# A change to a kernel

A Trainium2 kernel in raw Bass. Each change is traced through the code before it is run; then its result is given, and at the end why.

## The inputs

From the reference program:

~~~python
kernel_name = 'mk_seq_preln_d1_jaxref_r8_56d71a'
_drawn_inputs = setup_inputs
def setup_inputs(seed: int=0):
    np.random.seed(seed)
    _w = jnp.asarray
    def _L0_attn_setup():
        import math
        import jax, jax.numpy as jnp
        import numpy as np
        B, T, H = (2, 256, 128)
        NH, WINDOW = (16, 32)
        HD = H // NH
        key = jax.random.key(seed)
        ks = jax.random.split(key, 4)
        x = jax.random.normal(ks[0], (B, T, H), dtype=jnp.float32)
        W_qkv = jax.random.normal(ks[1], (H, 3 * H), dtype=jnp.float32) * (1.0 / math.sqrt(H))
        b_qkv = jnp.zeros((3 * H,), dtype=jnp.float32)
        W_out = jax.random.normal(ks[2], (H, H), dtype=jnp.float32) * (1.0 / math.sqrt(H))
        b_out = jnp.zeros((H,), dtype=jnp.float32)
        return {'x': x, 'W_qkv': W_qkv, 'b_qkv': b_qkv, 'W_out': W_out, 'b_out': b_out}
    _L0_attn_in = _L0_attn_setup()
    def _L0_ffn_setup():
        import jax, jax.numpy as jnp
        import numpy as np
        DIM = 128
        HID = 512
        E = 8
        TOPK = 2
        ALPHA = 2.0
        B, T = (1, 256)
        DOWN_SCALE = 0.01
        key = jax.random.key(seed)
        ks = jax.random.split(key, 8)
        s = 1.0 / np.sqrt(DIM)
        sh = 1.0 / np.sqrt(HID)
        return {'x': jax.random.normal(ks[0], (B, T, DIM), jnp.float32), 'w_router': jax.random.uniform(ks[1], (DIM, E), jnp.float32, -s, s), 'w_up': jax.random.uniform(ks[2], (E - 1, DIM, HID), jnp.float32, -s, s), 'w_gate': jax.random.uniform(ks[3], (E - 1, DIM, HID), jnp.float32, -s, s), 'w_down': jax.random.normal(ks[4], (E - 1, HID, DIM), jnp.float32) * DOWN_SCALE, 'ws_up': jax.random.uniform(ks[5], (DIM, HID), jnp.float32, -s, s), 'ws_gate': jax.random.uniform(ks[6], (DIM, HID), jnp.float32, -s, s), 'ws_down': jax.random.normal(ks[7], (HID, DIM), jnp.float32) * DOWN_SCALE}
    _L0_ffn_in = _L0_ffn_setup()
    _d = {'L0_attn_x': _L0_attn_in['x'], 'L0_attn_W_qkv': _L0_attn_in['W_qkv'], 'L0_attn_b_qkv': _L0_attn_in['b_qkv'], 'L0_attn_W_out': _L0_attn_in['W_out'], 'L0_attn_b_out': _L0_attn_in['b_out'], 'L0_ffn_w_router': _L0_ffn_in['w_router'], 'L0_ffn_w_up': _L0_ffn_in['w_up'], 'L0_ffn_w_gate': _L0_ffn_in['w_gate'], 'L0_ffn_w_down': _L0_ffn_in['w_down'], 'L0_ffn_ws_up': _L0_ffn_in['ws_up'], 'L0_ffn_ws_gate': _L0_ffn_in['ws_gate'], 'L0_ffn_ws_down': _L0_ffn_in['ws_down']}
    _x0 = _d['L0_attn_x']
    _d['L0_attn_x'] = jax.random.normal(jax.random.fold_in(jax.random.key(seed), 1), (8, 512, 128), dtype=_x0.dtype)
    del _x0
    return _d
def setup_inputs(seed=0):
    import zlib
    import numpy as np
    out = dict(_drawn_inputs(seed))
    spreads = {'L0_attn_b_qkv': (0.0, 0.1), 'L0_attn_b_out': (0.0, 0.1)}
    factors = {'L0_ffn_w_router': 3.015,
     'L0_ffn_w_up': 2.869,
     'L0_ffn_w_gate': 2.977,
     'L0_ffn_w_down': 2.875}
    for name, (base, spread) in spreads.items():
        noise = np.random.default_rng([zlib.crc32(name.encode()), seed]).standard_normal(out[name].shape)
        drawn = base * np.exp(spread * noise) if base else spread * noise
        out[name] = jnp.asarray(drawn.astype(out[name].dtype))
    for name, factor in factors.items():
        out[name] = (out[name] * factor).astype(out[name].dtype)
    return out
~~~

## The kernel

This version passes the check below. Parts that the changes do not touch are left out, as marked.

~~~python
import itertools
import math
from contextlib import ExitStack
import concourse.bass as bass
from concourse import mybir
def windowed_attention_top1_moe_kernel(
    nc, x, w_qkv, b_qkv, w_out, b_out, w_router, w_up, w_gate, w_down, ws_up, ws_gate, ws_down, out
):
    f32, f32r, bf16 = mybir.dt.float32, mybir.dt.float32r, mybir.dt.bfloat16
    i32, u32 = mybir.dt.int32, mybir.dt.uint32
    ALU = mybir.AluOpType
    ACT = mybir.ActivationFunctionType
    AX = mybir.AxisListType
    B, T, D = x.shape
    P = 128
    NH, HD, WIN = 16, 8, 32
    BLK = 32
    NJ = P // BLK
    KEYS = 2 * BLK
    HPG = BLK // HD
    NG = NH // HPG
    TPB = T // P
    NT = B * TPB
    TPP = 2
    PPB = TPB // TPP
    NP = B * PPB
    HALVES = 2
    GPH = NG // HALVES
    HPB = TPP * HPG
    E = w_router.shape[1]
    NE = E - 1
    HID = w_up.shape[2]
    NC = HID // P
    SHARED = NE
    MT = (NT * P - NE) // P + NE
    TO_TILE = 1.5 * 2.0**23 * P
    GATE, TOKEN = D, D + 1
    ROW = D + 4
    LATE = 2
    WARM = 128
    FILL = 10
# ... lines 42 to 47 stand in the diff
    SCALE = 1.0 / math.sqrt(HD)
    VW = HD + 1
    ctx = ExitStack()
    with ctx:
        place = {}
        def sb(name, shape, dt=f32):
            place[name] = nc.sbuf_base
            return ctx.enter_context(nc.sbuf_tensor(name, shape, dt))
        def sb_over(old, name, shape, dt=f32):
            return nc.alloc_sbuf_tensor_at(name, shape, dt, offset=place[old])
        def sem(name):
            return ctx.enter_context(nc.semaphore(name))
        wqkv_sb = sb("wqkv_sb", [P, 3 * D])
        bqkv_sb = sb("bqkv_sb", [P, 3])
        wout_sb = sb("wout_sb", [P, D])
        bout_sb = sb("bout_sb", [1, D])
        wr_sb = sb("wr_sb", [P, BLK])
        up_sb = sb("up_sb", [P, E, HID])
        gate_sb = sb("gate_sb", [P, E, HID])
        down_sb = sb("down_sb", [P, E, NC * D])
        ones = sb("ones", [P, NT * E])
        ident = sb("ident", [P, P])
        ident_h = sb("ident_h", [P, P], bf16)
        ones_h = sb("ones_h", [P, P], bf16)
        before_h = sb("before_h", [P, P], bf16)
        block_mask = sb("block_mask", [P, KEYS], bf16)
        mask_h = sb("mask_h", [P, HPB, KEYS], bf16)
        edge_h = sb("edge_h", [P, HPG, KEYS], bf16)
        pick_h = sb("pick_h", [P, NJ, BLK], bf16)
        minus_ident = sb("minus_ident", [P, P], f32r)
        bqk_sb = sb("bqk_sb", [P, 2])
        wqk_sb = sb("wqk_sb", [P, 2, D])
        by_dim = sb("by_dim", [P, P])
# ... lines 81 to 83 left out
        attn_bias = sb("attn_bias", [P, 1, D])
        rows = sb("rows", [P, NT, 2, ROW])
        x_all = rows[:, :, 1, 0:D]
# ... lines 87 to 97 left out
        xn = xn_base[:, 0 : TPB * D].rearrange("p (k d) -> p k d", d=D)
# ... lines 99 to 108 left out
        rden = sb("rden", [P, TPP, NH])
        On = sb("On", [P, TPP, D])
        OT = sb("OT", [P, TPP, D])
        proj = sb("proj", [P, TPP, D])
# ... lines 113 to 152 left out
        y = sb_over("xnT", "y", [P, RING, D])
# ... lines 154 to 159 left out
        psS = ctx.enter_context(nc.psum_tensor("psS", [P, 2, 1024], f32))
        psG = psS[:, :, :].rearrange("p a (g c) -> p (a g) c", c=512)
        psO = ctx.enter_context(nc.psum_tensor("psO", [P, 2, 512], f32))
        psA = ctx.enter_context(nc.psum_tensor("psA", [P, 512], f32))
        psB = ctx.enter_context(nc.psum_tensor("psB", [P, 512], f32))
        OPC = 256
        y_bank = (psB, psA, psO[:, 0, :], psO[:, 1, :])
# ... lines 167 to 182 left out
        norm_done, xt_done, xnT_ready = sem("norm_done"), sem("xt_done"), sem("xnT_ready")
        q_done, k_done, v_done = sem("q_done"), sem("k_done"), sem("v_done")
        q_ready, k_ready, v_ready = sem("q_ready"), sem("k_ready"), sem("v_ready")
# ... lines 186 to 190 left out
        op_done, proj_ready = sem("op_done"), sem("proj_ready")
        xb_done, res_done, st2_done = sem("xb_done"), sem("res_done"), sem("st2_done")
        wr_in, shared_in, experts_in = sem("wr_in"), [sem(f"shared_in{n}") for n in range(3)], [
            sem(f"experts_in{n}") for n in range(3)
        ]
        pads_written, pad_ready, rows_turned = sem("pads_written"), sem("pad_ready"), sem("rows_turned")
        xn2T_ready, logits_done = sem("xn2T_ready"), sem("logits_done")
        wide_logits_done, logitsT_ready = sem("wide_logits_done"), sem("logitsT_ready")
        logit_d_ready, logit_e_ready = sem("logit_d_ready"), sem("logit_e_ready")
        chosen_ready, counted, gates_ready, pos_ready = (
            sem("chosen_ready"), sem("counted"), sem("gates_ready"), sem("pos_ready"),
        )
        tile_at_ready = sem("tile_at_ready")
        weights_split, rstd_ready = sem("weights_split"), sem("rstd_ready")
        rows_by_pool, rows_by_act, rows_by_dve = sem("rows_by_pool"), sem("rows_by_act"), sem("rows_by_dve")
        ln2_step, norm2_ready, first_hi_ready, first_lo_ready = (
            sem("ln2_step"), sem("norm2_ready"), sem("first_hi_ready"), sem("first_lo_ready"),
        )
        aggregated, last_rstd = sem("aggregated"), sem("last_rstd")
        xn2T_hi_ready, xn2T_lo_ready = sem("xn2T_hi_ready"), sem("xn2T_lo_ready")
        x_scattered, base_scattered = sem("x_scattered"), sem("base_scattered")
        g_done, u_done, silu_done, h_done, down_done, base_done = (
            sem("g_done"), sem("u_done"), sem("silu_done"), sem("h_done"), sem("down_done"), sem("base_done"),
        )
        xs_in = [sem(f"xs_in{r}") for r in range(RING)]
        base_in = [sem(f"base_in{r}") for r in range(RING)]
        written = [sem(f"written{r}") for r in range(RING)]
        xT_ready = sem("xT_ready")
        eg_done, eu_done, esilu_done = sem("eg_done"), sem("eu_done"), sem("esilu_done")
        eh_done, w_taken = sem("eh_done"), sem("w_taken")
        ey_done, y_ready = sem("ey_done"), sem("y_ready")
        def loads(i, r):
            q = r % RING
# ... lines 224 to 230 stand in the diff
        after = {}
        @block.sync
        def _(sp):
            for b in range(B):
                sp.dma_start(x_all[:, b * TPB : (b + 1) * TPB, :], x_rows[:, b * TPB : (b + 1) * TPB, :]).then_inc(
                    x_in[b], 16
                )
            sp.dma_start(wr_sb[:, 0:E], w_router).then_inc(wr_in, 16)
            sp.dma_start(up_sb[:, SHARED, :], ws_up).then_inc(shared_in[0], 16)
            sp.dma_start(gate_sb[:, SHARED, :], ws_gate).then_inc(shared_in[1], 16)
            sp.dma_start(
                down_sb[:, SHARED, :].rearrange("p (c d) -> p c d", d=D), ws_down.rearrange("(c p) d -> p c d", p=P)
            ).then_inc(shared_in[2], 16)
            def spread_values(n):
                if n == 0:
                    sp.wait_ge(first_v_ready, 1)
                    sp.wait_ge(VD_even_zero, 2)
                else:
                    sp.wait_ge(v_ready, n)
                if n == 1:
                    sp.wait_ge(VD_odd_zero, 1)
                if n >= 2:
                    sp.wait_ge(pv_done, TPB * (n - 1))
                wide, from_v, done = VD[n % 2], V[:, n % 2, :, :, :], v_in[n % 2]
                for j in range(NJ):
                    r = slice(j * BLK, (j + 1) * BLK)
                    sp.dma_start(wide[r, :, 1, j, :, :], from_v[r, :, :, :]).then_inc(done, 16)
                    if j > 0:
                        sp.dma_start(wide[r, :, 0, j, :, :], from_v[(j - 1) * BLK : j * BLK, :, :, :]).then_inc(done, 16)
                sp.dma_start(wide[0:BLK, 1:, 0, 0, :, :], from_v[P - BLK :, 0 : TPB - 1, :, :]).then_inc(done, 16)
            def load_down(e):
                sp.dma_start(
                    down_sb[:, e, :].rearrange("p (c d) -> p c d", d=D), w_down[e, :, :].rearrange("(c p) d -> p c d", p=P)
                ).then_inc(experts_in[2], 16)
            def spread_keys(n):
                sp.wait_ge(k_ready, n + 1)
                if n == 1:
                    sp.wait_ge(zeros_ready, 3)
                else:
                    sp.wait_ge(s_done, HALVES * PPB * (n - 1))
# ... lines 271 to 311 left out
        def _(pool):
# ... lines 313 to 368 left out
            def moments(lo, hi, seen, count):
# ... lines 370 to 377 left out
                then(
                    pool.tensor_tensor(ln_a[:, t], ln_a[:, t], ln_a[:, t], ALU.mult),
                    pool.tensor_scalar(mean[:, t], mean[:, t], -0.5, 0.0, ALU.mult, ALU.add),
                    pool.tensor_scalar(ln_ve[:, t], ln_ve[:, t], 1.0 / D, EPS, ALU.mult, ALU.add),
# ... lines 382 to 403 left out
            def add_bias(n):
# ... lines 405 to 408 left out
                pool.tensor_tensor(xb, xb, attn_bias[:, :, :].to_broadcast([P, TPB, D]), ALU.add).then_inc(xb_done, 1)
            def residual(p):
                pool.wait_ge(proj_ready, p + 1)
                pool.wait_ge(xb_done, p // PPB + 1)
                xp = x_all[:, p * TPP : (p + 1) * TPP, :]
# ... lines 414 to 434 left out
            def normalise_rows(b, group):
                pool.wait_ge(norm2_ready, group)
                for g in range(b * TPB, (b + 1) * TPB):
                    last = pool.tensor_scalar(
                        rows[:, g, 0, 0:D], x_all[:, g, :], rstd[:, g : g + 1], ln_b[:, g : g + 1],
# ... lines 440 to 451 left out
            def make_pads():
                for odd in range(2):
                    pool.wait_ge(v_in[odd], 16 * 2 * NJ * B // 2)
# ... lines 455 to 457 left out
            EARLY, SPLITS = 5 * PPB, PPB
            for p in range(EARLY):
                b, h = divmod(p, PPB)
# ... lines 461 to 463 left out
                if p == 0:
# ... lines 465 to 471 left out
                    make(pool.memset(rows[:, :, 0, D:], 0.0))
# ... lines 473 to 502 left out
            residual(NP - 2)
# ... lines 504 to 512 left out
            last_deviations(0, TPP)
            last_deviations(TPP, TPB)
# ... lines 515 to 530 left out
            for g in range(NT):
                if g >= (B - 1) * TPB:
                    pool.wait_ge(base_done, g - (B - 1) * (TPB - 1) + 1)
                elif g % TPB == 0:
# ... lines 535 to 552 left out
        def _(act):
# ... lines 554 to 566 left out
            for t in range(2):
                nc.scalar.copy(
                    wqk_sb[:, t, :].rearrange("p (t g d h) -> p t g d h", t=1, g=NG, d=HD),
                    wqkv_sb[:, t * D : (t + 1) * D].rearrange(in_dims, t=1, g=NG, d=HD),
                ).then_inc(wqk_ready, 1)
            act.dma_start(gate_sb[:, 0:NE, :], w_gate.rearrange("e p h -> p e h")).then_inc(experts_in[1], 16)
            def normalise_first():
                act.wait_ge(shift_ready, 1)
                for k in range(TPP):
# ... lines 576 to 579 left out
            def evict_xnT(n, first=False):
                act.wait_ge(xt_done, n + 1)
                if not first:
                    act.wait_ge(v_done, n)
                    act.wait_ge(k_done, n)
                nc.scalar.copy(xnT[:, :], psA[:, :]).then_inc(xnT_ready, 1)
            def evict_q(n, odd, first=False):
                act.wait_ge(q_done, n + 1)
                if not first:
                    act.wait_ge(s_done, HALVES * PPB * (n - 1))
                nc.scalar.activation(
                    Qx[:, odd, :], psA[:, :], ACT.Identity, bias=bqk_sb[:, 0:1], scale=1.0
                ).then_inc(q_ready, 1)
            def evict_k(n, odd):
                act.wait_ge(k_done, n + 1)
                if n > 0:
                    if n > 1:
                        act.wait_ge(k_in, 16 * HPG * (n - 1))
                    nc.scalar.activation(
                        K[:, :], psB[:, :], ACT.Identity, bias=bqk_sb[:, 1:2], scale=1.0
                    ).then_inc(k_ready, 1)
                    return
                for h in range(HPG):
                    last = nc.scalar.activation(
                        Kx[:, odd, h, BLK : BLK + T // 2], psB[:, 0 : T // 2], ACT.Identity, bias=bk_of[:, h : h + 1], scale=head_of[:, h : h + 1]
                    )
                last.then_inc(k_ready, 1)
            def evict_v(n, odd):
                act.wait_ge(v_done, n + 1)
                if n >= 2:
                    act.wait_ge(v_in[odd], 16 * 2 * NJ * (n // 2))
                nc.scalar.copy(
                    V[:, odd, :, :, 0:HD], psB[:, :].rearrange("k (t h d) -> k t h d", t=TPB, d=HD)
                ).then_inc(v_ready, 1)
            def exponentials(p, half):
                act.wait_ge(shifted, p * HALVES + half + 1)
                if p > 0:
                    act.wait_ge(pt_done, (p - 1) * HALVES + half + 1)
                nc.scalar.activation(Pr[:, half, :], psS[:, half, :], ACT.Exp, scale=SCALE).then_inc(exp_done, 1)
            def evict_proj(p):
                act.wait_ge(op_done, p + 1)
                if p > 0:
                    act.wait_ge(res_done, p)
                nc.scalar.copy(proj[:, :, :], projected(p)).then_inc(proj_ready, 1)
            act.wait_ge(bqk_mm, 1)
            nc.scalar.copy(bqk_sb[:, :], psB[:, 0:2]).then_inc(bqk_ready, 1)
            normalise_first()
            evict_xnT(0, first=True)
            act.wait_ge(bqk_ready, 1)
            act.wait_ge(bk_of_ready, 1)
            evict_k(0, 0)
            evict_q(0, 0, first=True)
            def normalise_rows(b, group):
                act.wait_ge(norm2_ready, group)
                for g in range(b * TPB, (b + 1) * TPB):
                    last = nc.scalar.activation(
                        rows[:, g, 0, 0:D], x_all[:, g, :], ACT.Identity, bias=ln_b[:, g : g + 1], scale=rstd[:, g : g + 1]
                    )
                last.then_inc(rows_by_act, 1)
            def turned_batch(b):
                act.wait_ge(rows_turned, b + 1)
                act.wait_ge(s_done, HALVES * ((B - 1) * PPB if b < 4 else NP))
                bank = psO[:, 1, :] if b == B - 1 else psA[:, :]
                nc.scalar.copy(xn2T[:, b * T : (b + 1) * T], bank).then_inc(xn2T_ready, 1)
            def high_part(b):
                act.wait_ge(xn2T_ready, b + 1)
                act.wait_ge(pv_done, NT)
                nc.scalar.copy(xn2T_hi[:, b * T : (b + 1) * T], xn2T[:, b * T : (b + 1) * T]).then_inc(xn2T_hi_ready, 1)
# ... lines 648 to 666 stand in the diff
                pair(p)
            normalise_rows(3, 1)
            pair(NP - 3)
            normalise_rows(4, 1)
            turned_batch(0)
            turned_batch(1)
            pair(NP - 2)
            turned_batch(2)
            turned_batch(3)
            pair(NP - 1)
            turned_batch(4)
            def evict_logits(part):
                act.wait_ge(wide_logits_done, part + 1)
                if part > 0:
                    act.wait_ge(logits_done, part)
                nc.scalar.copy(logitsT[:, :], psB[:, :]).then_inc(logitsT_ready, 1)
            evict_logits(0)
            def shared_silu(b, c, first=False):
                act.wait_ge(g_done, b * NC + (c + 1))
                if c >= 2 or not first:
                    act.wait_ge(h_done, b * NC + (c - 1))
                else:
                    act.wait_ge(pv_done, NT)
                nc.scalar.activation(sg[:, c % 2, :], psS[:, c % 2, 512:], ACT.Silu).then_inc(silu_done, 1)
            shared_silu(0, 0, first=True)
            normalise_rows(6, 2)
            shared_silu(0, 1, first=True)
            turned_batch(5)
            high_part(1)
            shared_silu(0, 2)
            turned_batch(6)
            shared_silu(0, 3)
# ... lines 699 to 741 left out
        def _(dve):
# ... lines 743 to 774 left out
            for k in range(TPP, TPB):
# ... lines 776 to 789 left out
            nc.vector.tensor_copy(attn_bias[:, 0, :], psO[:, 1, 0:D]).then_inc(bias_ready, 1)
# ... lines 791 to 804 left out
            def turn_probs(p, half):
                dve.wait_ge(exp_done, p * HALVES + half + 1)
                if p > 0:
                    dve.wait_ge(pv_done, p * TPP)
                nc.vector.transpose(PT[:, half, :], Pr[:, half, :]).then_inc(pt_done, 1)
            def heads_sums(p):
                dve.wait_ge(pv_done, (p + 1) * TPP)
                o = psO[:, :, 0 : NH * VW].rearrange("q t (s v) -> q t s v", v=VW)
                nc.vector.reciprocal(rden[:, :, :], o[:, :, :, HD]).then_inc(rden_done, 1)
            def divide_heads(p):
                dve.wait_ge(rden_done, p + 1)
                for t in range(TPP):
                    o = psO[:, t, 0 : NH * VW].rearrange("q (h j v) -> q h j v", j=NJ, v=VW)
                    r = rden[:, t, :].rearrange("q (h j) -> q h j", j=NJ)
                    last = nc.vector.tensor_tensor(
                        On[:, t, :].rearrange("q (j h d) -> q h j d", j=NJ, d=HD), o[:, :, :, 0:HD],
                        r.unsqueeze(3).to_broadcast([P, NH // NJ, NJ, HD]), ALU.mult,
                    )
                last.then_inc(on_done, 1)
            def turn_heads(p):
                dve.wait_ge(on_done, p + 1)
                if p > 0:
                    dve.wait_ge(op_done, p)
                nc.vector.transpose(
                    OT[:, :, :].rearrange("q t d -> q (t d)"), On[:, :, :].rearrange("q t d -> q (t d)")
                ).then_inc(ot_done, 1)
            def moments(g):
                nc.vector.bn_stats(stats[:, g, :], x_all[:, g, :]).then_inc(st2_done, 1)
            def output(p):
                heads_sums(p)
                divide_heads(p)
                turn_heads(p)
            def moments_after(p):
                dve.wait_ge(res_done, p + 1)
                for g in range(p * TPP, (p + 1) * TPP):
                    moments(g)
# ... lines 841 to 848 stand in the diff
                    input_stats(3, stats1_done)
                turn_probs(p, 0)
# ... lines 851 to 856 stand in the diff
            def aggregate(k):
                dve.wait_ge(st2_done, (B - 1) * TPB + k + 1)
                nc.vector.bn_aggr(last_mv[:, k, :], stats[:, (B - 1) * TPB + k, :]).then_inc(aggregated, 1)
            def last_residual():
                dve.wait_ge(op_done, NP)
                dve.wait_ge(xb_done, B)
                x_last = x_all[:, NT - TPP :, :]
                nc.vector.tensor_tensor(x_last, x_last, psO[:, :, OPC : OPC + D], ALU.add).then_inc(res_done, 1)
                dve.wait_ge(res_done, NP)
                for g in range(NT - TPP, NT):
                    moments(g)
            def normalise_last(lo, hi, n):
                dve.wait_ge(aggregated, hi)
                dve.wait_ge(last_rstd, n)
                for k in range(lo, hi):
                    g = (B - 1) * TPB + k
                    last = nc.vector.tensor_scalar(
                        rows[:, g, 0, 0:D], x_all[:, g, :], last_mv[:, k, 0:1], rstd[:, g : g + 1],
                        ALU.subtract, ALU.mult,
                    )
                if hi == TPB:
                    last.then_inc(rows_by_dve, 1)
            def low_parts(b):
                dve.wait_ge(xn2T_hi_ready, b)
                dve.wait_ge(wide_logits_done, 1 if b < 4 else 2)
                t = slice(b * T, (b + 1) * T)
                nc.vector.tensor_tensor(xn2T_lo[:, t], xn2T[:, t], xn2T_hi[:, t].bitcast(f32), ALU.subtract).then_inc(
                    xn2T_lo_ready, 1
                )
            def shared_hidden(b, c, first=False):
                dve.wait_ge(u_done, b * NC + (c + 1))
                dve.wait_ge(silu_done, b * NC + (c + 1))
                if not first:
                    dve.wait_ge(down_done, b)
                nc.vector.tensor_tensor(hT[:, c, :], psS[:, c % 2, 0:512], sg[:, c % 2, :], ALU.mult).then_inc(h_done, 1)
            def shared_residual(b):
                dve.wait_ge(down_done, b + 1)
                xb = x_all[:, bass.ds(b * TPB, TPB), :]
                nc.vector.tensor_tensor(
                    xb, xb, psO[:, 1, :].rearrange("p (k d) -> p k d", d=D), ALU.add
# ... lines 897 to 899 left out
            def find_largest(part):
                t = slice(part * NT // 2, (part + 1) * NT // 2)
                dve.wait_ge(logits_done, part + 1)
                logits = psB[:, :].rearrange("p (k b e) -> p b k e", b=NJ, e=BLK)[:, :, :, 0:E]
# ... lines 904 to 931 left out
            in_tile = psB[:, 0 : NE * NT]
# ... lines 933 to 949 left out
            def place_in_choices():
                within = psA[:, 0 : NE * NT].rearrange("p (e g) -> p e g", e=NE)
# ... lines 952 to 982 left out
            shared_hidden(0, 0, first=True)
# ... lines 984 to 987 left out
            shared_hidden(0, 1, first=True)
            normalise_last(0, TPP, 1)
            normalise_last(TPP, TPB, 2)
            shared_hidden(0, 2, first=True)
            find_largest(0)
            low_parts(1)
            shared_hidden(0, 3, first=True)
# ... lines 995 to 1040 left out
                nc.vector.tensor_tensor(hs[:, r % 2, :], psS[:, r % 2, 0:512], sg[:, r % 2, :], ALU.mult).then_inc(
                    eh_done, 1
                )
            def expert_output(s, r):
                q = r % RING
                dve.wait_ge(ey_done, s + 1)
                dve.wait_ge(base_in[q], loads(s, r))
                if r >= RING:
                    dve.wait_ge(written[q], loads(s, r) - 16)
                nc.vector.scalar_tensor_tensor(
                    out=y[:, q, :], in0=y_bank[r % len(y_bank)][:, 0:D], scalar=base[:, q, GATE : GATE + 1], in1=base[:, q, 0:D],
                    op0=ALU.mult, op1=ALU.add,
                ).then_inc(y_ready, 1)
            expert_hidden(0, 0)
            for k in range(TPB):
                xk = x_all[:, (B - 1) * TPB + k, :]
                dve.wait_ge(down_done, B - 1 + (k + 1))
                nc.vector.tensor_tensor(xk, xk, psO[:, k % 2, 0:D], ALU.add).then_inc(base_done, 1)
            expert_x(2, 2)
            for s in range(1, MT):
                expert_hidden(s, s)
                if s + 2 < MT:
                    expert_x(s + 2, s + 2)
                if s >= LAG:
                    expert_output(s - LAG, s - LAG)
            for s in range(MT - LAG, MT):
                expert_output(s, s)
        @block.tensor
        def _(pe):
            mm = nc.tensor.matmul
            def turn_x(n, first=False):
                if first:
                    pe.wait_ge(first_normed, 1)
# ... lines 1074 to 1084 stand in the diff
                if n == 0:
                    mm(psB[:, 0 : T // 2], wqk_sb[:, 1, :], xnT[:, 0 : T // 2], start=True, stop=True)
                    mm(psO[:, 0, 0 : T // 2], wqk_sb[:, 1, :], xnT[:, T // 2 :], start=True, stop=True).then_inc(k_done, 1)
# ... lines 1088 to 1100 stand in the diff
                    last = mm(bank[:, w], xnT[:, w], wqkv_sb[:, 2 * D :], start=True, stop=True)
                last.then_inc(v_done, 1)
            def scores(p, groups=range(NG)):
                b, h = divmod(p, PPB)
                if h == 0 and groups.start == 0:
                    pe.wait_ge(q_ready, b + 1)
                    if b == 0:
                        pe.wait_ge(k_ready, 1)
                        pe.wait_ge(first_k_ready, 1)
                    else:
                        pe.wait_ge(k_in, 16 * HPG * b)
                if p > 0:
                    pe.wait_ge(exp_done, p * HALVES)
                for g in groups:
                    r = slice(g * BLK, (g + 1) * BLK)
                    mm(psG[:, g, :], pick_h[r, :, :], mask_h[r, :, :], start=True, stop=False, skip_group_check=True)
                for g in groups if h == 0 else ():
                    r = slice(g * BLK, (g + 1) * BLK)
                    mm(
                        psG[0:BLK, g, 0 : HPG * KEYS], pick_h[r, 0, :], edge_h[r, :, :],
                        start=False, stop=False, skip_group_check=True,
                    )
                for t in range(TPP):
                    for j in range(NJ):
                        at = (h * TPP + t) * P + j * BLK
                        for g in groups:
                            r = slice(g * BLK, (g + 1) * BLK)
                            last = mm(
                                psG[j * BLK : (j + 1) * BLK, g, t * HPG * KEYS : (t + 1) * HPG * KEYS],
                                Qx[r, b % 2, at : at + BLK], Kx[r, b % 2, :, at : at + KEYS],
                                start=False, stop=True, skip_group_check=True,
                            )
                last.then_inc(s_done, len(groups) // GPH)
            def shift_scores(p, half):
                pe.wait_ge(max_done, p * HALVES + half + 1)
                for n in range(GPH):
                    m = row_max[:, half, n * HPB : (n + 1) * HPB]
                    last = mm(
                        psG[:, half * GPH + n, :], minus_ident[:, :],
                        m.unsqueeze(2).to_broadcast([P, HPB, KEYS]), start=False, stop=True, skip_group_check=True,
                    )
                last.then_inc(shifted, 1)
            def weigh_values(p, t):
                b, half = divmod(p, PPB)
                if t == 0:
                    pe.wait_ge(pt_done, (p + 1) * HALVES)
                    if p > 0:
                        pe.wait_ge(on_done, p)
                    if p > NP - 3:
                        pe.wait_ge(proj_ready, p)
                    pe.wait_ge(v_in[b % 2], 16 * 2 * NJ * (b // 2 + 1))
                for hh in range(HPG):
                    for c in range(2):
                        for g in range(NG):
                            at = (((g % GPH) * TPP + t) * HPG + hh) * KEYS + c * BLK
                            last = mm(
                                psO[g * BLK : (g + 1) * BLK, t, hh * NJ * VW : (hh + 1) * NJ * VW],
                                PT[:, g // GPH, at : at + BLK], VD[b % 2][:, half * TPP + t, c, :, g * HPG + hh, :],
                                start=(c == 0), stop=(c == 1),
                            )
# ... lines 1161 to 1172 stand in the diff
            def keep_warm(bank, n):
                for _ in range(n):
                    mm(bank, ones_h[:, :], ones_h[:, :], start=True, stop=True)
            pe.wait_ge(filled, after["ones_h"])
            keep_warm(psS[:, 0, 0:P], WARM // 2)
            pe.wait_ge(filled, after["ident"])
            pe.wait_ge(bqkv_in, 16)
            pe.wait_ge(by_dim_ready, 1)
            mm(psB[:, 0:2], by_dim[:, :], bqkv_sb[:, 0:2], start=True, stop=True).then_inc(bqk_mm, 1)
            keep_warm(psS[:, 0, 0:P], 3 * WARM // 8)
            turn_x(0, first=True)
            pe.wait_ge(wqkv_in, 16)
            pe.wait_ge(wqk_ready, 2)
            pe.wait_ge(bv_wide_ready, 1)
            pe.wait_ge(wout_in, 16)
            pe.wait_ge(bout_in, 16)
            mm(psO[:, 1, 0:D], bv_wide[:, :], wout_sb[:, :], start=True, stop=False)
            mm(psO[:, 1, 0:D], ones[0:1, 0:P], bout_sb[0:1, :], start=False, stop=True).then_inc(bias_mm, 1)
            pe.wait_ge(bqk_ready, 1)
            keys(0)
            queries(0)
            pe.wait_ge(bias_ready, 1)
            values(0)
            pe.wait_ge(filled, after["masks"])
            pe.wait_ge(zeros_ready, 1)
            scores(0, range(GPH))
            scores(0, range(GPH, NG))
# ... lines 1200 to 1205 stand in the diff
                    pe.wait_ge(res_done, NP)
                if b in (0, 1, 2, 5):
                    pe.wait_ge(rows_by_pool, (0, 1, 2, 5).index(b) + 1)
                elif b < B - 1:
                    pe.wait_ge(rows_by_act, (3, 4, 6).index(b) + 1)
                else:
                    pe.wait_ge(rows_by_dve, 1)
                for k in range(TPB):
                    w = slice(k * P, (k + 1) * P)
                    bank = psO[:, 1, w] if b == B - 1 else psA[:, w]
                    last = nc.tensor.transpose(bank, rows[:, b * TPB + k, 0, 0:D], ident[:, :])
                last.then_inc(rows_turned, 1)
            def route(part):
                if part == 0:
                    pe.wait_ge(wr_in, 16)
                    pe.wait_ge(filled, after["ones_h"])
                    pe.wait_ge(v_ready, B - 1)
                    pe.wait_ge(proj_ready, NP - 3)
                else:
                    pe.wait_ge(logit_d_ready, 1)
                pe.wait_ge(xn2T_ready, (part + 1) * NJ)
                for j in range(NJ):
                    b = part * NJ + j
                    last = mm(
                        psB[j * BLK : (j + 1) * BLK, :], wr_sb[:, :], xn2T[:, b * T : (b + 1) * T], start=True, stop=True
                    )
                last.then_inc(wide_logits_done, 1)
            def turn_logits(part):
                pe.wait_ge(logitsT_ready, part + 1)
                for k in range(TPB):
                    w = slice(k * P, (k + 1) * P)
                    last = nc.tensor.transpose(psB[:, w], logitsT[:, w], ident[:, :])
                last.then_inc(logits_done, 1)
            def rank_tokens():
# ... lines 1240 to 1243 left out
                mm(psA[:, 0 : NE * NT], before_h[:, :], ch, start=True, stop=True)
                mm(psB[:, 0 : NE * NT], ones_h[:, :], ch, start=True, stop=True).then_inc(counted, 1)
            def shared_products(b, c, which, first, lower):
                t, w = bass.ds(b * T, T), slice(c * P, (c + 1) * P)
                if which == "gate":
                    bank, hi, lo, done = psS[:, c % 2, 512:], gate_hi[:, w], gate_lo[:, w], g_done
                else:
                    bank, hi, lo, done = psS[:, c % 2, 0:512], up_hi[:, w], up_lo[:, w], u_done
                mm(bank, lo, xn2T_hi[:, t], start=True, stop=False)
                mm(bank, hi, first_lo[:, :] if first or lower else xn2T_lo[:, t], start=False, stop=False)
                mm(bank, hi, xn2T_hi[:, t], start=False, stop=True).then_inc(done, 1)
            def shared_gate(b, c, first=False, lower=False):
                if c >= 2 or not first:
                    pe.wait_ge(h_done, b * NC + (c - 1))
                else:
                    pe.wait_ge(exp_done, NT - 1 + c)
                if c == 0 and first:
                    pe.wait_ge(first_lo_ready, 1)
                elif c == 0:
                    pe.wait_ge(xn2T_lo_ready, b)
                shared_products(b, c, "gate", first, lower)
            def shared_up(b, c, first=False, lower=False):
                shared_gate(b, c, first, lower)
                shared_products(b, c, "up", first, lower)
            def shared_down(b, first=False):
                pe.wait_ge(h_done, b * NC + NC)
                if first:
                    pe.wait_ge(xn2T_ready, B)
                else:
                    pe.wait_ge(base_done, b)
                for k in range(TPB):
                    if k == TPB // 2 and first:
                        turn_logits(1)
                    for c in range(NC):
                        last = mm(
                            psO[:, 1, k * D : (k + 1) * D], hT[:, c, k * P : (k + 1) * P],
                            down_sb[:, SHARED, c * D : (c + 1) * D], start=(c == 0), stop=(c == NC - 1),
                        )
                last.then_inc(down_done, 1)
# ... lines 1283 to 1316 stand in the diff
            shared_gate(0, 0, first=True)
            for t in range(TPP):
                weigh_values(NP - 1, t)
            shared_products(0, 0, "up", True, False)
            shared_gate(0, 1, first=True)
            project(NP - 1)
            shared_products(0, 1, "up", True, False)
            turn_rows(5)
            turn_logits(0)
            shared_up(0, 2, lower=True)
            turn_rows(6)
            shared_up(0, 3, lower=True)
            turn_rows(7)
            shared_up(1, 0)
            route(1)
            shared_down(0, first=True)
            shared_up(1, 1)
            shared_up(1, 2)
            rank_tokens()
            shared_up(1, 3)
            for b in range(2, B - 1):
                shared_up(b, 0)
                shared_down(b - 1)
                for c in range(1, NC):
                    shared_up(b, c)
            shared_up(B - 1, 0)
            shared_down(B - 2)
            for c in range(1, NC - 1):
                shared_up(B - 1, c)
            down_flat = down_sb[:, :, :].rearrange("p e h -> p (e h)")
            def weights_of(i):
                _, starts = nc.values_load_multi_w_load_instructions(
# ... lines 1349 to 1370 left out
            def expert_down(s, r, start):
# ... lines 1372 to 1374 left out
                elif r >= 2:
                    pe.wait_ge(base_done, B - 1 + TPB)
                for c in range(NC):
                    last = mm(
                        y_bank[r % len(y_bank)][:, 0:D], hs[:, r % 2, c * P : (c + 1) * P], down_flat[:, bass.ds(start + c * D, D)],
# ... lines 1380 to 1385 left out
            for k in range(TPB):
                pe.wait_ge(base_done, B - 1 + max(k - 1, 0))
                for c in range(NC):
                    last = mm(
                        psO[:, k % 2, 0:D], hT[:, c, k * P : (k + 1) * P], down_sb[:, SHARED, c * D : (c + 1) * D],
# ... lines 1391 to 1419 left out
~~~

## The check

Each version is built for the chip and then run in the instruction-level simulator with its race detector on. The run must end, and the outputs must be finite and agree with the reference within bounds. A version can fail by a data race, a semaphore race, a deadlock, NaN or inf, wrong values, a read of memory that it has not written, or a refusal by the build. The simulator fills memory that was never written with NaN and refuses most reads of bytes that still belong to an earlier tile.

## Change 1, to the kernel above

~~~diff
--- before.py
+++ after.py
@@ -42,6 +42,7 @@
     PADS = 4
     RING = 4
     TAKEN = 3
+    LATER = 12
     NOBODY = 2 * NT * P
     ALPHA, EPS = 2.0, 1e-5
     MASKED = -1e30
@@ -224,7 +225,8 @@
             return 16 * (i // RING + 1) if isinstance(i, int) else i * (16 // RING) + (16 - (16 // RING) * q)
         def projected(p):
             if p < NP - 3:
-                return psB[:, 0 : TPP * D].rearrange("p (t d) -> p t d", d=D)
+                bank = psA if p < NP - 4 else psB
+                return bank[:, 0 : TPP * D].rearrange("p (t d) -> p t d", d=D)
             return psO[:, :, OPC : OPC + D]
         x_rows = x.rearrange("b (k p) d -> p (b k) d", p=P)
         block = ctx.enter_context(nc.Block(no_gpsimd_drain=True))
@@ -648,19 +650,20 @@
             def pair(p):
                 b, h = divmod(p, PPB)
                 n, odd = b + 1, (b + 1) % 2
+                if n < B and h == 1:
+                    evict_q(n, odd, first=n < 2)
+                elif n < B and p > 0:
+                    evict_xnT(n)
+                exponentials(p, 0)
+                if p == 0:
+                    evict_xnT(n)
+                exponentials(p, 1)
                 if 2 <= p < NP - 1:
                     evict_proj(p - 2)
-                exponentials(p, 0)
-                if p in (0, 2):
-                    evict_xnT(n)
-                exponentials(p, 1)
                 if n < B and h == 0:
                     evict_k(n, odd)
-                    evict_q(n, odd, first=n < 2)
                 elif n < B:
                     evict_v(n, odd)
-                    if n + 1 < B and n > 1:
-                        evict_xnT(n + 1)
                 if p >= NP - 2:
                     evict_proj(p - 1)
             for p in range(NP - 3):
@@ -841,8 +844,8 @@
             for p in range(NP):
                 find_max(p, 0)
                 find_max(p, 1)
-                if 1 < p < NP - 1:
-                    moments_after(p - 2)
+                if 2 < p < LATER:
+                    moments_after(p - 3)
                 if p > 0:
                     output(p - 1)
                 else:
@@ -851,6 +854,8 @@
                 turn_probs(p, 1)
                 if p + 4 < B:
                     input_stats(p + 4, stats1_done)
+                if LATER - 1 <= p < NP - 1:
+                    moments_after(p - 2)
                 if p >= NP - 2:
                     moments_after(p - 1)
             output(NP - 1)
@@ -1074,11 +1079,15 @@
                 pe.wait_ge(norm_done, n + 1)
                 if not first:
                     pe.wait_ge(q_ready, n)
+                if n > 2:
+                    pe.wait_ge(proj_ready, (n - 1) * PPB - 2)
                 for k in range(TPB):
                     last = nc.tensor.transpose(psA[:, k * P : (k + 1) * P], xn[:, k, :], ident[:, :])
                 last.then_inc(xt_done, 1)
             def queries(n):
                 pe.wait_ge(xnT_ready, n + 1)
+                if n > 1:
+                    pe.wait_ge(proj_ready, n * PPB - 3)
                 mm(psA[:, :], wqk_sb[:, 0, :], xnT[:, :], start=True, stop=True).then_inc(q_done, 1)
             def keys(n):
                 pe.wait_ge(xnT_ready, n + 1)
@@ -1088,13 +1097,10 @@
                     return
                 if n >= 2:
                     pe.wait_ge(v_ready, n - 1)
-                    pe.wait_ge(proj_ready, n * PPB - 3)
                 mm(psB[:, :], wqk_sb[:, 1, :], xnT[:, :], start=True, stop=True).then_inc(k_done, 1)
             def values(n):
                 if n > 0:
                     pe.wait_ge(k_ready, n + 1)
-                if n > 1:
-                    pe.wait_ge(proj_ready, n * PPB - 2)
                 bank = psO[:, 1, :] if n == 0 else psB[:, :]
                 for k in range(TPB):
                     w = slice(k * P, (k + 1) * P)
@@ -1161,12 +1167,14 @@
                 last.then_inc(pv_done, 1)
             def project(p):
                 pe.wait_ge(ot_done, p + 1)
-                if p < NP - 3:
-                    b, h = divmod(p + 1, PPB)
+                if p < NP - 4:
+                    b, h = divmod(p + 2, PPB)
                     if h == 0:
-                        pe.wait_ge(k_ready, b + 2)
+                        pe.wait_ge(xnT_ready, b + 2)
                     else:
-                        pe.wait_ge(v_ready, b + 1)
+                        pe.wait_ge(q_ready, b + 2)
+                elif p == NP - 4:
+                    pe.wait_ge(v_ready, B - 1)
                 for t in range(TPP):
                     last = mm(projected(p)[:, t, :], OT[:, t, :], wout_sb[:, :], start=True, stop=True)
                 last.then_inc(op_done, 1)
@@ -1200,6 +1208,7 @@
             def turn_rows(b):
                 if b == 0:
                     pe.wait_ge(q_ready, B)
+                    pe.wait_ge(proj_ready, NP - 4)
                 elif b < B - 1:
                     pe.wait_ge(xn2T_ready, b)
                 else:
@@ -1283,34 +1292,32 @@
             for p in range(NP):
                 b, h = divmod(p, PPB)
                 n = b + 1
+                if p > 0:
+                    weigh_values(p - 1, 0)
+                if p == 0:
+                    shift_scores(p, 0)
+                if n == B:
+                    turn_rows(2 * h + 1)
+                elif h == 0:
+                    turn_x(n)
+                else:
+                    queries(n)
+                if p > 0:
+                    shift_scores(p, 0)
+                    weigh_values(p - 1, 1)
+                shift_scores(p, 1)
                 if 2 <= p < NP - 1:
                     project(p - 2)
-                if n == B:
-                    turn_rows(2 * h + 1)
-                if p > 0:
-                    weigh_values(p - 1, 0)
-                shift_scores(p, 0)
-                if p in (0, 2):
-                    turn_x(n)
-                if p > 0:
-                    weigh_values(p - 1, 1)
-                shift_scores(p, 1)
                 if n < B and h == 0:
                     keys(n)
                 elif n < B:
                     values(n)
                 if p >= NP - 3:
                     turn_rows(2 * (p - NP + 3))
-                elif h == 1 and p > 1:
-                    turn_x(n + 1)
-                elif h == 0 and p > 0:
-                    queries(n)
                 if p >= NP - 2:
                     project(p - 1)
                 if p + 1 < NP:
                     scores(p + 1)
-                if p == 0:
-                    queries(n)
             route(0)
             pe.wait_ge(weights_split, 4)
             pe.wait_ge(shared_in[2], 16)
~~~

### Trace

Constants: B=8, TPB=4, NT=32, TPP=2, PPB=2, NP=16, HALVES=2, GPH=2, HPG=4.

1. Hunks in order.
- `LATER = 12` is a new Python constant.
- `projected`: projections 0..11 move from psB to psA columns 0:256. Projection 12 stays in psB, and 13..15 in psO.
- ACT `pair`: `evict_q` or `evict_xnT` moves ahead of the exponentials, and `evict_proj(p-2)` after them. `evict_xnT(n+1)` at odd p goes.
- DVE: `moments_after` lags by 3 for p=3..11 and by 2 for p=11..14.
- PE `turn_x` and `queries` gain proj_ready waits; `keys` and `values` lose theirs.
- `project` waits on xnT_ready or q_ready, or on v_ready for p=12.
- `turn_rows(0)` gains proj_ready 12.
- PE main loop: weigh, turn/queries, shift, weigh, shift, project, keys/values, scores.

2. Coverage. On PE, turn_x(n) runs at p=2n-2 (n=1..7 at p=0,2,..12) and queries(n) at p=2n-1 (1..13). keys(n) is at even p and values(n) at odd p. On ACT, evict_xnT(1) is at p=0 between the exponentials, evict_xnT(n) at p=2n-2, evict_q(n) at p=2n-1, evict_k at even p and evict_v at odd p. Each runs once and in matching order. Moments: p=3..11 gives 0..8, p=11..14 gives 9..12, and `if p >= NP - 2` gives 13 and 14. `last_residual` does 15. All 16 pairs are counted once and in order, so the st2_done thresholds keep their meaning.

3. psA, first trips. turn_x(1) at p=0 waits q_ready 1, so evict_q(0) has read psA. evict_xnT(1) raises xnT_ready to 2. queries(1) at p=1 waits `xnT_ready, n + 1` = 2. turn_x(2) at p=2 waits q_ready 2. project(0) at p=2 takes divmod(2,2)=(1,0) and waits xnT_ready 3, so the transposes are out of psA. queries(2) at p=3 waits proj_ready 2*2-3=1, which is evict_proj(0). project(1) takes (1,1) and waits q_ready 3, which is evict_q(2).

4. psA, a middle trip, n=5. turn_x(5) at p=8 waits q_ready 5 and proj_ready 4*2-2=6, which covers projections 0..5; project(5) ran at p=7. project(6) at p=8 waits xnT_ready 6. queries(5) at p=9 waits proj_ready 7, and project(7) waits q_ready 6. Every change of owner of the bank has a wait on the reader's completion. The n=2 gap in `if n > 2` is harmless, since no projection exists before p=2.

5. psA, last trips. project(10) at p=12 waits xnT_ready 8, and queries(7) at p=13 waits proj_ready 11. project(11) waits q_ready 8. turn_rows(0) at the end of p=13 writes psA; its new `pe.wait_ge(proj_ready, NP - 4)` is 12, meaning evict_proj(11) has read the bank. No overlap.

6. psB with waits removed. keys(n) needs the previous values evicted: `v_ready, n - 1`. Batch 0 raises first_v_ready, as `spread_values` shows, so v_ready n-1 covers values(n-1). values(n) waits k_ready n+1. keys(1) follows xnT_ready 2 and scores(0), which waited k_ready 1 and first_k_ready. The removed proj_ready waits guarded projections no longer in psB. project(12) at p=14 waits v_ready 7, the eviction of values(7). route(0) waits proj_ready 13, which is evict_proj(12). Closed.

7. Can xnT be overwritten while still read? evict_xnT(n) waits v_done n and k_done n. queries(n-1) is covered because turn_x(n), whose xt_done is awaited, waited q_ready n. Nothing is left open.

8. Does the new order deadlock PE, ACT and DVE? ACT at p blocks first on turn_x or queries, which PE issues after weigh_values(p-1,0). That needs pt_done 2p, from exponentials at ACT p-1 and turn_probs at DVE p-1, plus on_done p-1, also DVE p-1. All precede. The q wait at p=3 needs proj_ready 1, issued by ACT at p=2. No cycle there.

9. Does moving project behind shift_scores(p,1) block DVE? output(p-1) calls turn_heads(p-1), which waits op_done p-1, that is project(p-2) at PE p. Before that project PE needs max_done for (p,1), and both find_max calls precede output on DVE. It also needs ot_done p-1 from DVE p-1, and an eviction ACT issues at the head of p. exponentials(p,·) need only pt_done of p-1. The chain moves.

10. DVE moments. At p=3 it waits res_done 1: residual(0) follows evict_proj(0) at ACT p=2. At p=11 moments_after(9), behind turn_probs, needs evict_proj(9) at ACT 11 and project(9) at PE 11. The latter waits q_ready 7, evict_q(6) at the head of ACT 11. None waits on DVE beyond p=11's turn_probs. At p=14 pairs 12 and 13 need evict_proj(12) and evict_proj(13), both in ACT pair(14). project(13) waits ot_done 14 from output(13), done earlier in DVE 14.

11. Pool. Its `EARLY` loop is largely left out, so its order of normalising against residuals cannot be read. What can be compared is what turn_x(n) needs. New, at p=2n-2, it needs DVE through p=2n-3, so residual(2n-6), and evict_proj(2n-5), which also needs residual(2n-6). Old, at the end of p=2n-3, it needed DVE 2n-4 with moments_after(2n-6), the same residual. A Pool order that worked before meets no newly required residual here.

12. Tail. At p=14 weigh(13,0) now precedes turn_rows(1). It needs pt_done 28 from DVE 13 and exponentials of pair(13), both before ACT's turned_batch(1). At p=15 weigh(14,0) precedes turn_rows(3) and waits proj_ready 14, evict_proj(13) at the end of pair(14). ACT reaches turned_batch(3) only after that, so rows_turned 4 can still come. turned_batch(0..3) wait s_done 28, scores through p=13, issued by the end of PE 12. normalise_rows(3,1) on ACT follows pair(12). If group 1 is batches 0..4, it needs moments through pair 9, done in DVE 11 as before.

13. Other buffers. evict_q(n) waits s_done 4(n-1), so the older batch in Qx[n%2] is finished. evict_proj(p) keeps `res_done, p` for proj. shift_scores(p,0) still precedes the exponential for every p, with p=0 handled apart. `bank[:, 0 : TPP * D]` is 256 fp32 columns, half a bank, and ACT may read PSUM. No new SBUF is used.

14. Weighing. The riskiest new access is the projection in psA between transposes and queries. It is closed by xnT_ready/q_ready in `project`, proj_ready in `turn_x` and `queries`, and finally `proj_ready, NP - 4` in `turn_rows`. The remaining risk is the unprinted Pool order. The forecast is a pass.

Verdict before the run: it passes the check (chance of passing: 85 in 100).

### Result

The version passed the check.

## Why change 1 passed

A near version failed with a data race:

~~~text
PsumBankConflict: PSUM bank conflict (core 0): Activation READ(psA) and the earlier PE WRITE(psA) both use PSUM bank 6, partitions 0-31, and nothing orders them: the earlier instruction is PE instruction #1644 and engine Activation is only synchronized with PE instructions through #1636.
Prior Instruction I-5261 :  PE Matmult out=[dt.float32@psA_set+384:[[512, 128], [1, 128]]] in=[dt.float32@ident_set:[[128, 128], [1, 128]], dt.float32@rows_set+792:[[8448, 128], [1, 128]]] start_tensor_calc=True stop_tensor_calc=True is_transpose=True tile_size=(128, 128) tile_position=(0, 0)  update:S[rows_turned]++1
[cut]
~~~

From that version to this one:

~~~diff
--- before.py
+++ after.py
@@ -1209,4 +1209,5 @@
                 if b == 0:
                     pe.wait_ge(q_ready, B)
+                    pe.wait_ge(proj_ready, NP - 4)
                 elif b < B - 1:
                     pe.wait_ge(xn2T_ready, b)
~~~

The move of projections 0..11 into psA makes the hand-over to `turn_rows(0)` a place that needs its own wait. At p=13 PE issues `project(11)`, the four matmuls of `values(7)`, then `turn_rows(0)`, whose four transposes also write psA. `evict_q(7)` opens ACT's `pair(13)`, while `evict_proj(11)` comes only after both exponentials. So `pe.wait_ge(q_ready, B)` does not cover that read. `pe.wait_ge(proj_ready, NP - 4)` does: 12 means `evict_proj(11)` has read psA.

The near version lacks exactly that line. Its message names a PE transpose into `psA_set+384` from `rows_set+792`. Since 792 = 3*264, that is tile 3, the last transpose of `turn_rows(0)`, and it updates `rows_turned`. The ACT read is likely `evict_proj(11)`: it waits `op_done` 12, and four values matmuls plus four transposes are the 8 instructions between #1636 and #1644.

The rule comes from the message (same bank and partitions, nothing orders them). The Trainium skill's PSUM page agrees that two engines on one bank and quadrant collide. No chip run is shown.

The trace in hindsight. The forecast was right. Step 5 decided it: it names the added wait and the projection it covers.

Step 8, "ACT at p blocks first on turn_x or queries", fails at p=0, 14 and 15: p=0 starts with `exponentials(0, 0)`, and n=8 evicts nothing there.

Step 9, "need only pt_done of p-1", is false: `exponentials` also waits `shifted`, `p * HALVES + half + 1`. Its "an eviction ACT issues at the head of p" fails at p=14, where `project(12)` waits `v_ready` 7, from `evict_v(7)` near the end of `pair(13)`. Its "that is project(p-2) at PE p" fails at p=15, where `turn_heads(14)` waits for `project(13)`, issued at PE 14. The chain still moves.

Steps 11 and 12 rested on unprinted code (Pool's order, and what group 1 holds); the pass settles that doubt for the simulator.

To carry over. When a product moves to another PSUM bank, list every later writer of that bank, including the one after the loop's last trip, and check that each waits for the last reader rather than for an earlier eviction on the same engine.
